# A change to a kernel

A Trainium2 kernel in raw Bass. Each change is traced through the code before it is run; then its result is given, and at the end why.

## The inputs

From the reference program:

~~~python
kernel_name = 'mk_adj_ffn_d1_adj_r2_1a37ab'
_drawn_inputs = setup_inputs
def setup_inputs(seed: int=0):
    np.random.seed(seed)
    _w = jnp.asarray
    def _rec_inputs():
        import jax
        import jax.numpy as jnp
        _gk = jax.random.key(seed)
        x = -0.0002422 + 1 * jax.random.normal(jax.random.fold_in(_gk, 1), (128, 128, 128), jnp.float32)
        _a = jax.random.bernoulli(jax.random.fold_in(_gk, 2), 0.125, (128, 128, 128))
        _a = jnp.logical_or(_a, jnp.swapaxes(_a, -1, -2))
        _a = jnp.logical_or(_a, jnp.eye(128, dtype=bool))
        adj = _a.astype(jnp.int32)
        return (x, adj)
    x, adj = _rec_inputs()
    def _L0_gnn_setup():
        import jax, jax.numpy as jnp
        import numpy as np
        NEG_INF = -9000000000000000.0
        LEAKY_SLOPE = 0.2
        key = jax.random.key(seed)
        k1, k2, k3, k4, k5, k6 = jax.random.split(key, 6)
        B, N, D = (256, 200, 128)
        hidden = jax.random.normal(k1, (B, N, D), dtype=jnp.float32)
        adj = jax.random.randint(k2, (B, N, N), 0, 5, dtype=jnp.int32)
        a0 = jax.random.normal(k3, (D,), dtype=jnp.float32)
        a1 = jax.random.normal(k4, (D,), dtype=jnp.float32)
        a2 = jax.random.normal(k5, (D,), dtype=jnp.float32)
        a3 = jax.random.normal(k6, (D,), dtype=jnp.float32)
        return {'hidden': hidden, 'adj': adj, 'a0': a0, 'a1': a1, 'a2': a2, 'a3': a3}
    _L0_gnn_all = _L0_gnn_setup()
    _L0_gnn_in = {k: v for k, v in _L0_gnn_all.items() if k in ('a0', 'a1', 'a2', 'a3')}
    del _L0_gnn_all
    def _L0_ffn_setup():
        import jax, jax.numpy as jnp
        import numpy as np
        D_MODEL = 128
        N_EXPERTS = 16
        HIDDEN = 256
        SCALE = 0.02
        key = jax.random.key(seed)
        ks = jax.random.split(key, 5)
        x = jax.random.normal(ks[0], (4, 4096, D_MODEL), dtype=jnp.float32)
        gate_w = jax.random.normal(ks[1], (D_MODEL, N_EXPERTS), dtype=jnp.float32) * SCALE
        gate_b = jnp.zeros((N_EXPERTS,), dtype=jnp.float32)
        w1 = jax.random.normal(ks[2], (N_EXPERTS, D_MODEL, HIDDEN), dtype=jnp.float32) * SCALE
        w2 = jax.random.normal(ks[3], (N_EXPERTS, D_MODEL, HIDDEN), dtype=jnp.float32) * SCALE
        w3 = jax.random.normal(ks[4], (N_EXPERTS, HIDDEN, D_MODEL), dtype=jnp.float32) * SCALE
        return {'x': x, 'gate_w': gate_w, 'gate_b': gate_b, 'w1': w1, 'w2': w2, 'w3': w3}
    _L0_ffn_all = _L0_ffn_setup()
    _L0_ffn_in = {k: v for k, v in _L0_ffn_all.items() if k in ('gate_w', 'gate_b', 'w1', 'w2', 'w3')}
    del _L0_ffn_all
    return {'x': x, 'adj': adj, 'L0_gnn_a0': _L0_gnn_in['a0'], 'L0_gnn_a1': _L0_gnn_in['a1'], 'L0_gnn_a2': _L0_gnn_in['a2'], 'L0_gnn_a3': _L0_gnn_in['a3'], 'L0_ffn_gate_w': _L0_ffn_in['gate_w'], 'L0_ffn_gate_b': _L0_ffn_in['gate_b'], 'L0_ffn_w1': _L0_ffn_in['w1'], 'L0_ffn_w2': _L0_ffn_in['w2'], 'L0_ffn_w3': _L0_ffn_in['w3']}
def setup_inputs(seed=0):
    import zlib
    import numpy as np
    out = dict(_drawn_inputs(seed))
    spreads = {'L0_ffn_gate_b': (0.0, 0.8)}
    factors = {'L0_ffn_gate_w': 8.0, 'L0_ffn_w1': 8.0, 'L0_ffn_w2': 8.0, 'L0_ffn_w3': 8.0}
    for name, (base, spread) in spreads.items():
        noise = np.random.default_rng([zlib.crc32(name.encode()), seed]).standard_normal(out[name].shape)
        drawn = base * np.exp(spread * noise) if base else spread * noise
        out[name] = jnp.asarray(drawn.astype(out[name].dtype))
    for name, factor in factors.items():
        out[name] = (out[name] * factor).astype(out[name].dtype)
    return out
~~~

## The kernel

This version passes the check below. Parts that the changes do not touch are left out, as marked.

~~~python
import concourse.bass as bass
from concourse import mybir
from contextlib import ExitStack
def gnn_then_moe(nc: bass.Bass, x, adj, a0, a1, a2, a3, gate_w, gate_b, w1, w2, w3, out):
    f32, bf16, i32, u32, u16 = (mybir.dt.float32, mybir.dt.bfloat16, mybir.dt.int32, mybir.dt.uint32,
                                mybir.dt.uint16)
    ALU, ACT, AX = mybir.AluOpType, mybir.ActivationFunctionType, mybir.AxisListType.X
    ds = bass.ds
    P = 128
    B, N, D = x.shape
    E, _, H = w1.shape
    K = 4
    T = 4
    G = B // T
    C = T * D
    TOP = 2
    EPS = 1e-5
    SLOPE = 0.2
    ROOT = 2.0 ** 28
    SQUARES = 2
    TOKENS = B * N
    HC = H // P
    ROW = D + 6
    ROW2 = ROW + D
    RSTD, SHIFT, G0, SLOT1, G1, DEST = range(D, ROW)
    GATE = [G0, G1]
    W2 = 2 * P
    EW = 2 * H + HC * D
    UNIT = 1024
    AREA = 18 * UNIT
    IDLE = AREA - 3 * W2
    ROWS = E // 2 * AREA
    UP = 2 * H
    S = 12
    SURE = (TOKENS - E * (W2 - 1)) // W2
    PAIRS = TOKENS // W2 - SURE
    TILES = SURE + E // 2 + PAIRS
    TURNS_EACH = TILES // S
    BITS = 18
    MARK = 1 << BITS
    NOWHERE = 1 << 26
    EARLY = G - 6
    EARLY_TURNS = (EARLY * T * P - E * (W2 - 1)) // W2 // S
    LAST = 5
    def spread(a, b):
        n, k = len(a) + len(b), len(a)
        return [a[(i + 1) * k // n - 1] if (i + 1) * k // n > i * k // n else b[i - i * k // n] for i in range(n)]
    wholes = [("whole", i) for i in range(SURE)]
    lones = [("lone", i) for i in range(E // 2)]
    mixed = [("mixed", i) for i in range(PAIRS)]
    first = EARLY_TURNS * S
    TILE = wholes[:first] + spread(mixed[:-LAST], spread(lones, wholes[first:])) + mixed[-LAST:]
    COPIES = [sum({"whole": 1, "lone": 0, "mixed": 2}[TILE[i][0]] for i in range(j % S, j + 1, S))
              for j in range(TILES)]
    HB, SB, XQ = 4, 6, 6
    T2 = 2 * T
    first_list = nc.dram_tensor("first_list", (ROWS, ROW), f32, kind="Internal").ap()
    second_list = nc.dram_tensor("second_list", (ROWS, ROW2), f32, kind="Internal").ap()
    x_v = x.rearrange("b n d -> n b d")
    adj_v = adj.rearrange("b n m -> n b m")
    table_row = nc.dram_tensor("table_row", (P, TOP), i32, kind="Internal").ap()
    out_rows = out.rearrange("b n d -> (b n) d")
    ctx = ExitStack()
    with ctx:
        def sb(name, shape, dt=f32):
            return ctx.enter_context(nc.sbuf_tensor(name, shape, dt))
        def pb(name, shape, dt=f32):
            return ctx.enter_context(nc.psum_tensor(name, shape, dt))
        def sem(name):
            return ctx.enter_context(nc.semaphore(name))
        X = sb("X", [P, XQ, C])
        wts = sb("wts", [P, E * EW])
        ident = sb("ident", [P, P])
        late = sb("late", [P, max((3 * K + 6) * C, S * 2 * UP)])
        hTa = late[:, (2 * K + 6) * C:(3 * K + 6) * C].rearrange("p (k c) -> p k c", k=K), \
            late[:, 0:K * C].rearrange("p (k c) -> p k c", k=K)
        score = late[:, K * C:(K + 1) * C]
        prob = late[:, (K + 1) * C:(K + 3) * C].rearrange("p (q c) -> p q c", q=2)
        adjt = late[:, (K + 3) * C:(K + 5) * C].bitcast(i32).rearrange("p (q c) -> p q c", q=2)
        adjb = late[:, (K + 5) * C:(K + 6) * C].bitcast(bf16)[:, 0:C]
        pen = late[:, (K + 6) * C:(2 * K + 6) * C].bitcast(bf16).rearrange("p (q k c) -> p q k c", q=2, k=K)
        minusb = sb("minusb", [P, P], bf16)
        stats = sb("stats", [P, 2, 2, T, 3])
        veps = sb("veps", [P, 2, 2, T])
        norm = sb("norm", [P, 2, 2, T, 2])
        shift = sb("shift", [P, SQUARES])
        minus_half = sb("minus_half", [P, 2, T])
        negmean = sb("negmean", [P, 2, T])
        h = sb("h", [P, HB, C])
        hT = sb("hT", [P, 2, C])
        acol = sb("acol", [P, K])
        probT = sb("probT", [P, C])
        negmax = sb("negmax", [P, 2, T])
        unused = sb("unused", [P, T])
        rowsum = sb("rowsum", [P, 2, T])
        rinv = sb("rinv", [P, 2, T])
        stage = sb("stage", [P, SB, T * ROW])
        x1T = sb("x1T", [P, C])
        mean = sb("mean", [P, P])
        gwc = sb("gwc", [P, E])
        scaled = sb("scaled", [P, T, E])
        gwt = sb("gwt", [P, E])
        gbias = sb("gbias", [P, E])
        logit = sb("logit", [P, T, E])
        best = sb("best", [P, T2, 8])
        bestix = sb("bestix", [P, T2, 8], u32)
        eiota = sb("eiota", [P, E])
        onehot = sb("onehot", [P, 2, T2, TOP * E], bf16)
        takensum = sb("takensum", [P, TOP * E])
        before = sb("before", [P, TOP * E], bf16)
        hit = sb("hit", [P, T2, TOP * E])
        nine = sb("nine", [P, E])
        up = sb("up", [P, E])
        upr = sb("upr", [P, E])
        odd = sb("odd", [P, E])
        base = sb("base", [P, TOP * E], bf16)
        unit = sb("unit", [P, P], bf16)
        slot = sb("slot", [P, SB, T], i32)
        gap = sb("gap", [P, 2, T2])
        e2 = sb("e2", [P, 2, T2])
        den = sb("den", [P, T2])
        dest = sb("dest", [P, B], i32)
        lower = sb("lower", [P, P], bf16)
        ones = sb("ones", [P, P], bf16)
        count = sb("count", [P, TOP, E])
        count_i = sb("count_i", [P, TOP, E], i32)
        full_i = sb("full_i", [P, TOP, E], i32)
        half_i = sb("half_i", [P, TOP, E], i32)
        units_i = sb("units_i", [P, TOP, E], i32)
        seq = sb("seq", [P, TOP, 3 * E])
        skip = sb("skip", [P, TOP, 3 * E])
        zeroE = sb("zeroE", [P, 3 * E])
        entry = sb("entry", [P, 3 * E])
        sign = sb("sign", [P, TOP, 3, E])
        place = sb("place", [P, TOP, 3, E])
        upto = sb("upto", [P, TOP, 3 * E])
        tileno = sb("tileno", [P, 1])
        parity_i = sb("parity_i", [P, 1], i32)
        swap = sb("swap", [P, 1])
        past = sb("past", [P, TOP, 3 * E])
        behind = sb("behind", [P, TOP, 3 * E])
        within = sb("within", [P, TOP, 3 * E])
        within2 = sb("within2", [P, TOP, 3 * E])
        within3 = sb("within3", [P, TOP, 3 * E])
        within4 = sb("within4", [P, TOP, 3 * E])
        mine = sb("mine", [P, TOP, 3 * E])
        myword = sb("myword", [P, TOP, 3 * E])
        which = sb("which", [P, TOP])
        idle = sb("idle", [P, TOP])
        word = sb("word", [P, TOP])
        table = sb("table", [P, TOP], i32)
        table_i = sb("table_i", [1, P, TOP], i32)
        steps_f = sb("steps_f", [P, TOP, E])
        lone_i = sb("lone_i", [P, TOP, E], i32)
        early = sb("early", [P, TOP, E])
        ecount_i = sb("ecount_i", [P, E], i32)
        efull_i = sb("efull_i", [P, E], i32)
        eupto = sb("eupto", [P, E])
        epast = sb("epast", [P, E])
        ebehind = sb("ebehind", [P, E])
        ewhich = sb("ewhich", [P, 1])
        ewithin = sb("ewithin", [P, E])
        estep = sb("estep", [P, E])
        eword = sb("eword", [P, E])
        emine = sb("emine", [P, E])
        emyword = sb("emyword", [P, E])
        etable = sb("etable", [P, 1])
        etable_i = sb("etable_i", [1, P], i32)
        fstart = sb("fstart", [P, TOP, E])
        left = sb("left", [1, S])
        left_f = sb("left_f", [1, S])
        real_i = sb("real_i", [1, S], i32)
        padrow = sb("padrow", [P, TOP, E], i32)
        padf = sb("padf", [P, TOP, E])
        pads = sb("pads", [P, TOP, E])
        padding = sb("padding", [P, 2, ROW2])
        TURNS = 4
        xin = sb("xin", [P, S, 2, ROW2])
        we = late[:, 0:S * 2 * UP].rearrange("p (u a c) -> p u a c", u=S, a=2)
        xT = sb("xT", [P, 2, W2])
        silu = sb("silu", [P, 2, HC * W2])
        hid = sb("hid", [P, 2, HC * W2])
        bank = [pb(f"bank{i}", [P, 512]) for i in range(4)]
        psS = pb("psS", [P, T, K * D])
        psT, psE, psO, psL = bank
        psG = [psS[:, 0, :], psS[:, 1, :]]
        psU = [psS[:, 2, :], psS[:, 3, :]]
        psX = [bank[0], bank[1]]
        psY = [bank[2], bank[3]]
        s_const = sem("s_const")
        s_const2 = sem("s_const2")
        s_base = sem("s_base")
        s_small = sem("s_small")
        s_x = [sem(f"s_xg{i}") for i in range(XQ)]
        s_adj = [sem(f"s_adj{i}") for i in range(2)]
        s_turn2 = sem("s_turn2")
        s_turn = sem("s_turn")
        s_w = sem("s_w")
        s_st1 = sem("s_st1")
        s_ve = sem("s_ve")
        s_rs = sem("s_rs")
        s_sh = sem("s_sh")
        s_neg = sem("s_neg")
        s_h = sem("s_h")
        s_hTp = sem("s_hTp")
        s_hT = sem("s_hT")
        s_hTa = sem("s_hTa")
        s_S = sem("s_S")
        s_adjb = sem("s_adjb")
        s_pen = sem("s_pen")
        s_squares = sem("s_squares")
        s_sel = sem("s_sel")
        s_nm = sem("s_nm")
        s_leaky = sem("s_leaky")
        s_prob = sem("s_prob")
        s_probTp = sem("s_probTp")
        s_probT = sem("s_probT")
        s_O = sem("s_O")
        s_rinv = sem("s_rinv")
        s_x1 = sem("s_x1")
        s_st2 = sem("s_st2")
        s_x1Tp = sem("s_x1Tp")
        s_x1T = sem("s_x1T")
        s_wmean = sem("s_wmean")
        s_gwc = sem("s_gwc")
        s_scaled = sem("s_scaled")
        s_L = sem("s_L")
        s_logit = sem("s_logit")
        s_best = sem("s_best")
        s_bestix = sem("s_bestix")
        s_dest = sem("s_dest")
        s_oh = sem("s_oh")
        s_cum = sem("s_cum")
        s_tsum = sem("s_tsum")
        s_before = sem("s_before")
        s_hit = sem("s_hit")
        s_gap = sem("s_gap")
        s_e2 = sem("s_e2")
        s_den = sem("s_den")
        s_g1 = sem("s_g1")
        s_g2 = sem("s_g2")
        s_slot = sem("s_slot")
        s_scat = [sem(f"s_scat{i}") for i in range(SB)]
        s_pad = sem("s_pad")
        s_count = sem("s_count")
        s_mid = sem("s_mid")
        s_padrow = sem("s_padrow")
        s_real = sem("s_real")
        s_tab = sem("s_tab")
        s_tabw = sem("s_tabw")
        s_table = sem("s_table")
        s_counted = sem("s_counted")
        s_ecount = sem("s_ecount")
        s_etab = sem("s_etab")
        s_etabT = sem("s_etabT")
        s_etable = sem("s_etable")
        s_lone = sem("s_lone")
        s_par = sem("s_par")
        s_padded = [sem(f"s_padded{r}") for r in range(TOP)]
        s_in = [sem(f"s_in{i}") for i in range(S)]
        s_we = [sem(f"s_we{i}") for i in range(S)]
        s_xn = [sem(f"s_xn{i}") for i in range(TURNS)]
        s_xTp = [sem(f"s_xTp{i}") for i in range(TURNS)]
        s_xT = [sem(f"s_xT{i}") for i in range(TURNS)]
        s_G = [sem(f"s_G{i}") for i in range(TURNS)]
        s_U = [sem(f"s_U{i}") for i in range(TURNS)]
        s_silu = [sem(f"s_silu{i}") for i in range(TURNS)]
        s_hid = [sem(f"s_hid{i}") for i in range(TURNS)]
        s_Y = [sem(f"s_Y{i}") for i in range(TURNS)]
        s_y = [sem(f"s_y{i}") for i in range(TURNS)]
        s_z = [sem(f"s_z{i}") for i in range(S)]
        CONSTS = 12
        AT = 2 * T * E
        def stage_v(p):
            return stage[:, p, :].rearrange("p (t c) -> p t c", t=T)
        def stage_pair(j):
            return stage[:, ds(2 * j % SB, 2), :].rearrange("p a (t c) -> p (a t) c", t=T)
        def wait(eng, s, value):
            if not isinstance(value, int) or value > 0:
                eng.wait_ge(s, value)
        def wait_apart(eng, *waits):
            waits = [(s, v if isinstance(v, int) else eng.snap(v)) for s, v in waits]
            eng.wait_ge(s_const, CONSTS)
            for s, value in waits:
                wait(eng, s, value)
        LAST_LAG = 6
        def steps(body):
            for s in range(-1, G + LAST_LAG):
                body(s, lambda lag: 0 <= s - lag < G)
        def to_send(s):
            if s < G + 2:
                return range(max(s - 7, 0), max(s - 6, 0))
            return {G + 2: range(0), G + 3: range(G - 5, G - 3), G + 4: range(G - 3, G - 2)}.get(s, range(G - 2, G))
        def pair(s, lag):
            return (s - lag) // 2 if 0 < s - lag < G and (s - lag) % 2 else None
        def norms(s):
            return slice(0 if s + 1 < G else 1, 2 if 0 <= s - 4 < G else 1)
        def tiles(eng, body, ahead, r, turns=1, between=None):
            first, end = r * TILES, (r + 1) * TILES
            def fixed(j):
                body(j // S, j % S, lambda d: first <= j + d < end)
            at, last = first // S + turns, (end - 2) // S
            for j in range(first - ahead, at * S):
                fixed(j)
                if between:
                    between(j)
            with eng.Fori(at, last) as n:
                for u in range(S):
                    body(n, u, lambda d: True)
            for j in range(last * S, end + 1):
                fixed(j)
        def wait_in(eng, n, u, d):
            wait(eng, s_in[(u + d) % S], (n + (u + d) // S + 1) * 32)
        def done(eng, sems, n, u, d):
            wait(eng, sems[(u + d) % TURNS], n * (S // TURNS) + (u + d) // TURNS + 1)
        block = ctx.enter_context(nc.Block())
        @block.sync
        def _(sp):
            def load_x(g):
                wait(sp, s_x1, g - XQ + 1)
                sp.dma_start(X[:, g % XQ, :].rearrange("p (t d) -> p t d", t=T),
                             x_v[:, ds(g * T, T), :]).then_inc(s_x[g % XQ], 16)
            def load_adj(g):
                wait(sp, s_squares, g - 1)
                sp.dma_start(adjt[:, g % 2, :].rearrange("p (t d) -> p t d", t=T),
                             adj_v[:, ds(g * T, T), :]).then_inc(s_adj[g % 2], 16)
            def load_expert(e):
                sp.dma_start(wts[:, ds(e * EW, H)], w1[ds(e, 1), :, :].rearrange("e d h -> d (e h)")
                             ).then_inc(s_w, 16)
                sp.dma_start(wts[:, ds(e * EW + H, H)], w2[ds(e, 1), :, :].rearrange("e d h -> d (e h)")
                             ).then_inc(s_w, 16)
                sp.dma_start(wts[:, ds(e * EW + 2 * H, HC * D)].rearrange("p (c o) -> p c o", c=HC),
                             w3[ds(e, 1), :, :].rearrange("e (c p) o -> p (e c) o", p=P)).then_inc(s_w, 16)
            load_x(0)
            load_adj(0)
            load_x(1)
            for k, a in enumerate((a0, a1, a2, a3)):
                sp.dma_start(acol[:, k:k + 1], a.rearrange("(d o) -> d o", o=1)).then_inc(s_small, 16)
            sp.dma_start(gwt[:, :], gate_w).then_inc(s_small, 16)
            sp.dma_start(gbias[:, :], gate_b.partition_broadcast(P)).then_inc(s_small, 16)
            for g in range(G):
                if g > 0:
                    load_adj(g)
                if g + 2 < G:
                    load_x(g + 2)
                if 0 <= g - 2 < E:
                    load_expert(g - 2)
                if g == E + 2:
                    sp.wait_ge(s_pad, 2)
                    for r, rows, width in ((0, first_list, ROW), (1, second_list, ROW2)):
                        sp.dma_start(rows[IDLE:IDLE + W2, :].rearrange("(p k) c -> p k c", k=2), padding[:, :, 0:width]
                                     ).then_inc(s_padded[r], 16)
            def early_word(r, j):
                return sp.value_load(etable_i[0:1, ds(2 * j, 1)])
            def unit_word(r, i):
                return sp.value_load(table_i[0:1, ds(i, 1), r])
            def whole_word(r, j):
                return unit_word(r, 2 * j)
            def lone_word(r, e):
                return sp.value_load(lone_i[0:1, r, e:e + 1])
            def rows_of(word):
                return nc.s_assert_within(word & (MARK - 1), 0, ROWS - W2,
                                          skip_runtime_bounds_check_because="places lie in their area")
            def copy_weights(word, u, a):
                e = (word >> BITS) & (E - 1)
                sp.dma_start(we[:, u, a, :], wts[:, ds(e * EW, UP)]).then_inc(s_we[u], 16)
            LISTS = ((first_list, ROW), (second_list, ROW2))
            def load_rows(r, word, u, a):
                rows, width = LISTS[r]
                sp.dma_start(xin[:, u, a, 0:width], rows[ds(rows_of(word), P), :]).then_inc(s_in[u], 16)
            def load_whole(r, word, u):
                rows, width = LISTS[r]
                sp.dma_start(xin[:, u, :, 0:width],
                             rows[ds(rows_of(word), W2), :].rearrange("(k p) c -> p k c", p=P)
                             ).then_inc(s_in[u], 16)
                sp.sem_inc(s_in[u], 16)
                copy_weights(word, u, 0)
            def load_tile(r, j):
                kind, i = TILE[j]
                u = j % S
                wait(sp, s_z[u], (r * TURNS_EACH + j // S) * 32)
                if kind == "whole":
                    load_whole(r, whole_word(r, i), u)
                for a in range(2):
                    if kind == "lone":
                        load_rows(r, lone_word(r, 2 * i + a), u, a)
                    if kind == "mixed":
                        word = unit_word(r, 2 * SURE + 2 * i + a)
                        load_rows(r, word, u, a)
                        copy_weights(word, u, a)
            def load_whole_turns(r, word_of):
                with sp.Fori(r * TURNS_EACH + 1, r * TURNS_EACH + EARLY_TURNS) as n:
                    for u in range(S):
                        sp.wait_ge(s_z[u], n * 32)
                        sp.sem_inc(s_turn, 1)
                        load_whole(r, word_of(r, (n - r * TURNS_EACH) * S + u), u)
            for i in range(SB):
                sp.wait_ge(s_scat[i], len(range(i, EARLY, SB)) * T * 16)
            sp.wait_ge(s_w, 3 * E * 16)
            sp.wait_ge(s_etable, 1)
            for u in range(S):
                load_whole(0, early_word(0, u), u)
            load_whole_turns(0, early_word)
            for i in range(SB):
                sp.wait_ge(s_scat[i], len(range(i, G, SB)) * T * 16)
            sp.wait_ge(s_table, 16)
            sp.wait_ge(s_lone, 1)
            sp.wait_ge(s_padded[0], (E + 1) * 16)
            sp.wait_ge(s_real, 1)
            for j in range(EARLY_TURNS * S, TILES - S):
                load_tile(0, j)
            real = [sp.value_load(real_i[0:1, u:u + 1], min_val=(TURNS_EACH - 1) * 32, max_val=TURNS_EACH * 32)
                    for u in range(S - LAST, S)]
            for j in range(TILES - S, TILES):
                load_tile(0, j)
            for u in range(S - LAST):
                sp.wait_ge(s_z[u], TURNS_EACH * 32)
            for u in range(LAST):
                sp.wait_ge(s_z[S - LAST + u], real[u])
                sp.sem_inc(s_turn, 1)
            for j in range(S):
                load_tile(1, j)
            load_whole_turns(1, whole_word)
            sp.wait_ge(s_padded[1], (E + 1) * 16)
            for j in range(EARLY_TURNS * S, TILES):
                load_tile(1, j)
            for u in range(S):
                sp.wait_ge(s_z[u], 2 * TURNS_EACH * 32)
        @block.gpsimd
        def _(pool):
            nc.gpsimd.memset(ident[:, :], 0.0).then_inc(s_const2, 1)
            nc.gpsimd.memset(ones[:, :], 1.0).then_inc(s_const2, 1)
            nc.gpsimd.memset(minus_half[:, :, :], -0.5).then_inc(s_const, 1)
            nc.gpsimd.memset(before[:, :], 0.0).then_inc(s_const, 1)
            for k in range(SQUARES):
                nc.gpsimd.memset(shift[:, k:k + 1], -ROOT * (k + 1)).then_inc(s_const, 1)
            nc.gpsimd.memset(zeroE[:, :], 0.0).then_inc(s_const, 1)
            nc.gpsimd.memset(padding[:, :, :], 0.0).then_inc(s_const2, 1)
            nc.gpsimd.iota(eiota[:, :], [[1, E]], base=0, channel_multiplier=0,
                           allow_small_or_imprecise_dtypes=True).then_inc(s_const, 1)
            nc.gpsimd.iota(tileno[:, :], [[0, 1]], base=0, channel_multiplier=1,
                           allow_small_or_imprecise_dtypes=True).then_inc(s_const, 1)
            nc.gpsimd.iota(entry[:, :], [[1, 3 * E]], base=0, channel_multiplier=0,
                           allow_small_or_imprecise_dtypes=True).then_inc(s_const2, 1)
            nc.gpsimd.iota(nine[:, :], [[9, E]], base=0, channel_multiplier=0,
                           allow_small_or_imprecise_dtypes=True).then_inc(s_const2, 1)
            nc.gpsimd.iota(odd[:, :], [[0, E // 2], [1, 2]], base=0, channel_multiplier=0,
                           allow_small_or_imprecise_dtypes=True).then_inc(s_const2, 1)
            nc.gpsimd.iota(dest[:, :], [[N, B]], base=0, channel_multiplier=1).then_inc(s_const, 1)
            nc.gpsimd.iota(parity_i[:, :], [[0, 1]], base=0, channel_multiplier=1).then_inc(s_par, 1)
            nc.gpsimd.memset(unit[:, :], 0.0).then_inc(s_const2, 1)
            pool.wait_ge(s_const2, 7)
            nc.gpsimd.memset(unit[0:1, :], float(UNIT)).then_inc(s_const, 1)
            nc.gpsimd.affine_select(out=ident[:, :], in_=ident[:, :], compare_op=ALU.not_equal, fill=1.0,
                                    base=0, pattern=[[-1, P]], channel_multiplier=1).then_inc(s_const, 1)
            nc.gpsimd.affine_select(out=lower[:, :], in_=ones[:, :], compare_op=ALU.is_gt, fill=0.0,
                                    base=0, pattern=[[1, P]], channel_multiplier=-1).then_inc(s_const, 1)
            nc.gpsimd.memset(padding[:, :, SLOT1:SLOT1 + 1].bitcast(i32), NOWHERE).then_inc(s_pad, 1)
            nc.gpsimd.memset(padding[:, :, DEST:DEST + 1].bitcast(i32), NOWHERE).then_inc(s_pad, 1)
            nc.gpsimd.memset(takensum[:, :], 0.0).then_inc(s_const, 1)
            def step(s, on):
                if on(5):
                    g = s - 5
                    wait(pool, s_scat[g % SB], g // SB * (T * 16))
                    pool.wait_ge(s_sh, s + 1)
                    nc.gpsimd.tensor_copy(stage_v(g % SB)[:, :, DEST].bitcast(i32), dest[:, ds(g * T, T)]
                                          ).then_inc(s_dest, 1)
                    nc.gpsimd.tensor_copy(stage_v(g % SB)[:, :, RSTD:SHIFT + 1], norm[:, (s + 1) % 2, 1, :, :]
                                          ).then_inc(s_dest, 1)
                if s < G + 4:
                    ln, b = norms(s), s % 2
                    wait(pool, s_st1, min(s + 2, G))
# ... lines 473 to 503 left out
            def first_out(n, u, on):
                if on(-1):
                    done(pool, s_y, n, u, -1)
                    pool.sem_inc(s_turn2, 1)
                    u = (u - 1) % S
                    for k in range(2):
                        pool.indirect_dma_start(
                            second_list[:, :],
                            bass.IndirectOffsetOnAxis(ap=xin[:, u, k, SLOT1:SLOT1 + 1].bitcast(i32), axis=0),
                            xin[:, u, k, :], None, bounds_check=ROWS - 1, oob_is_err=False
                        ).then_inc(s_z[u], 16)
            def second_out(n, u, on):
                if on(-1):
                    done(pool, s_y, n, u, -1)
                    pool.sem_inc(s_turn2, 1)
                    u = (u - 1) % S
                    for k in range(2):
                        pool.indirect_dma_start(
                            out_rows[:, :],
                            bass.IndirectOffsetOnAxis(ap=xin[:, u, k, DEST:DEST + 1].bitcast(i32), axis=0),
                            xin[:, u, k, 0:D], None, bounds_check=TOKENS - 1, oob_is_err=False
                        ).then_inc(s_z[u], 16)
# ... lines 526 to 530 left out
        def _(act):
            act.wait_ge(s_const, CONSTS)
            nc.scalar.activation(unused[:, :], minus_half[:, 0, :], ACT.Exp)
            def step(s, on):
                b = s % 2
                if on(0):
# ... lines 537 to 539 left out
                    wait(act, s_S, s - 1)
                    for k in range(SQUARES):
                        last = nc.scalar.activation(pen[:, s % 2, k, :], adjt[:, s % 2, :], ACT.Square,
                                                    scale=ROOT, bias=shift[:, k:k + 1])
# ... lines 544 to 588 left out
            def tile(n, u, on):
                w = u % 2
                if on(0):
                    done(act, s_hid, n, u, -2)
                    done(act, s_G, n, u, 0)
                    nc.scalar.activation(silu[:, w, :], psG[w], ACT.Silu).then_inc(s_silu[u % TURNS], 1)
                if on(1):
                    done(act, s_U, n, u, -1)
                    done(act, s_xTp, n, u, 1)
                    nc.scalar.activation(xT[:, 1 - w, :], psX[1 - w][:, 0:W2], ACT.Copy
                                         ).then_inc(s_xT[(u + 1) % TURNS], 1)
            def pad(r, rows, width, e):
                row = act.value_load(padrow[0:1, r, e:e + 1], min_val=0, max_val=ROWS - P)
                act.dma_start(rows[ds(row, P), :], padding[:, 0, 0:width]).then_inc(s_padded[r], 16)
# ... lines 603 to 620 left out
        def _(dve):
            v = nc.vector
            def constants():
                dve.wait_ge(s_const, CONSTS)
                for r in range(TOP):
                    v.tensor_scalar(sign[:, r, 0, :], odd[:, :], -2.0, 1.0, ALU.mult, ALU.add).then_inc(s_base, 1)
# ... lines 627 to 646 left out
            def places():
                dve.wait_ge(s_par, 1)
                dve.wait_ge(s_base, 9)
                link(v.tensor_scalar(parity_i[:, :], parity_i[:, :], 1, W2.bit_length() - 1, ALU.bitwise_and,
                                     ALU.logical_shift_left))
                v.tensor_scalar(swap[:, :], parity_i[:, :], -float(W2), None, ALU.add)
                link(v.scalar_tensor_tensor(nine[:, :], eiota[:, :], float(MARK), upr[:, :], ALU.mult, ALU.add))
                for r in range(TOP):
                    for a in (0, 1):
                        v.scalar_tensor_tensor(place[:, r, a, :], odd[:, :], swap[:, 0:1], nine[:, :], ALU.mult, ALU.add)
                    last = v.scalar_tensor_tensor(place[:, r, 2, :], odd[:, :], -float(P), nine[:, :], ALU.mult, ALU.add)
                link(last)
            links = [0]
            def link(ins):
                links[0] += 1
                ins.then_inc(s_mid, 1)
                dve.wait_ge(s_mid, links[0])
            def two_stats(b, ln, t, rows):
                return v.bn_stats(stats[:, b, ln, t:t + 2, :].rearrange("p t c -> p (t c)"), rows)
# ... lines 666 to 683 left out
            def step(s, on):
# ... lines 685 to 760 left out
                if on(0):
                    dve.wait_ge(s_adjb, s + 1)
                    wait(dve, s_S, s - 1)
                    for k in range(SQUARES, K):
                        last = v.tensor_scalar(pen[:, s % 2, k, :], adjb, float(k + 1), ROOT * ROOT,
                                               ALU.not_equal, ALU.mult)
# ... lines 767 to 893 left out
        def _(pe):
            mm = nc.tensor.matmul
            pe.wait_ge(s_const, CONSTS)
            def step(s, on):
                def turn_rows():
                    pe.wait_ge(s_h, s + 1)
                    wait(pe, s_hT, s)
                    for t in range(T):
                        last = nc.tensor.transpose(psT[:, t * D:(t + 1) * D], h[:, s % HB, t * D:(t + 1) * D],
                                                   ident[:, :])
                    last.then_inc(s_hTp, 1)
# ... lines 905 to 951 left out
                if pair(s, 5) is not None:
# ... lines 953 to 958 left out
                    LE = TOP * E
# ... lines 960 to 984 left out
            def expert(word):
                return (word >> BITS) & (E - 1)
            def experts_early(r, j):
                return [expert(pe.value_load(etable_i[0:1, ds(2 * j, 1)]))] * 2
            def experts_whole(r, j):
                return [expert(pe.value_load(table_i[0:1, ds(2 * j, 1), r]))] * 2
            def experts_of(r, j):
                kind, i = TILE[j]
                if kind == "lone":
                    return [2 * i, 2 * i + 1]
                if kind == "mixed":
                    return [expert(pe.value_load(table_i[0:1, ds(2 * SURE + 2 * i + a, 1), r])) for a in range(2)]
                return (experts_whole if r or j >= EARLY_TURNS * S else experts_early)(r, i)
            def weights_whole(r, n, u):
                wait(pe, s_we[u], (r * COPIES[TILES - S + u] + n - r * TURNS_EACH + 1) * 16)
                return [(we[:, u, 0, :], slice(0, W2))]
            def weights_of(r, j):
                kind, i = TILE[j]
                u, halves = j % S, (slice(0, P), slice(P, W2))
                if kind == "whole":
                    wait(pe, s_we[u], (r * COPIES[TILES - S + u] + COPIES[j]) * 16)
                    return [(we[:, u, 0, :], slice(0, W2))]
                if kind == "mixed":
                    wait(pe, s_we[u], (r * COPIES[TILES - S + u] + COPIES[j]) * 16)
                    return [(we[:, u, a, :], halves[a]) for a in range(2)]
                return [(wts[:, e * EW:e * EW + UP], halves[a]) for a, e in enumerate((2 * i, 2 * i + 1))]
# ... lines 1011 to 1047 left out
            def tile_at(r, j):
                tile(r, r * TURNS_EACH + j // S, j % S,
                     (lambda: weights_of(r, j)) if 0 <= j < TILES else None,
                     (lambda: experts_of(r, j - 1)) if j > 0 else None, j + 1 < TILES)
# ... lines 1052 to 1066 left out
_INS = ['x', 'adj', 'L0_gnn_a0', 'L0_gnn_a1', 'L0_gnn_a2', 'L0_gnn_a3', 'L0_ffn_gate_w', 'L0_ffn_gate_b',
        'L0_ffn_w1', 'L0_ffn_w2', 'L0_ffn_w3']
_OUTS = [((128, 128, 128), 'float32')]
def kernel(**inputs):
# ... lines 1071 to 1076 left out
    for name in _INS:
        a = _np.ascontiguousarray(inputs[name])
        arrays[f"in_{name}_dram"] = a
        args.append(nc.dram_tensor(f"in_{name}_dram", a.shape, _mybir.dt.from_np(a.dtype), kind="ExternalInput").ap())
    for i, (shape, dtype) in enumerate(_OUTS):
        dt = _mybir.dt.from_np(_np.dtype(dtype))
        args.append(nc.dram_tensor(f"out_{i}_dram", shape, dt, kind="ExternalOutput").ap())
# ... lines 1084 to 1088 left out
~~~

## The check

Each version is built for the chip and then run in the instruction-level simulator with its race detector on. The run must end, and the outputs must be finite and agree with the reference within bounds. A version can fail by a data race, a semaphore race, a deadlock, NaN or inf, wrong values, a read of memory that it has not written, or a refusal by the build. The simulator fills memory that was never written with NaN and refuses most reads of bytes that still belong to an earlier tile. The race detector takes semaphore waits and drains, with what follows from them, as order. Queue order serves between TensorE's matmuls and transposes, except in the row-tile case below; on another engine it does not order a compute instruction's write after an earlier compute instruction's read, whatever the distance. It also counts as data races, when nothing orders them, two engines on one PSUM bank and 32-partition quadrant, reads included; two matmuls from different row tiles of one tiling mode into one bank and quadrant; and two Pool instructions in which different Q7 cores both read or both write the same 16 partitions, the cores being counted from each operand's start partition. A wait on an engine's compute instruction covers its earlier compute instructions. Most reads of SBUF or PSUM bytes last written under another tensor's name are refused, padding included.

## Change 1, to the kernel above

~~~diff
--- before.py
+++ after.py
@@ -17,7 +17,7 @@
     EPS = 1e-5
     SLOPE = 0.2
     ROOT = 2.0 ** 28
-    SQUARES = 2
+    SQUARES = 1
     TOKENS = B * N
     HC = H // P
     ROW = D + 6
~~~

### Trace

1. The diff has one hunk: `SQUARES = 2` becomes `SQUARES = 1`. It reaches these places:
 - `shift = sb("shift", [P, SQUARES])`, now [128, 1].
 - The Pool loop `for k in range(SQUARES)`, which memsets `shift` and increments `s_const`.
 - The ScalarE loop that writes `pen[:, s % 2, k, :]` with `ACT.Square`.
 - The VectorE loop `for k in range(SQUARES, K)`, which writes `pen` from `adjb`.

2. Shape of `shift`: the Pool loop writes column 0 with `-ROOT * (k + 1)` = -2^28. The ScalarE loop reads `bias=shift[:, k:k + 1]` only at k = 0. That is the same tensor name and the written column, so no index passes the end. The tensor shrinks by 4 bytes per partition, so space is not a concern.

3. Coverage of `pen`: previously ScalarE wrote k = 0, 1 and VectorE wrote k = 2, 3. Now ScalarE writes k = 0 and VectorE writes k = 1, 2, 3. All four planes are still written once per group, and none is written by both engines.

4. Would plane k = 1 get a usable value from VectorE? `v.tensor_scalar(pen[:, s % 2, k, :], adjb, float(k + 1), ROOT * ROOT, ALU.not_equal, ALU.mult)` gives 0 where `adjb` equals 2, else 2^56. The ScalarE form gives (2^28·adj − 2·2^28)^2, which is 0 at adj = 2 and 2^56 at adj = 1 or 3. With adj in {0, 1} the two forms differ at adj = 0: 2^58 against 2^56. Both are enormous penalties. The added instruction has the operand form of its k = 2 and k = 3 neighbours: bf16 tensor in SBUF, immediates, bf16 output in SBUF. Values do not break here.

5. Order around the extra VectorE write: `dve.wait_ge(s_adjb, s + 1)` precedes the input read, and `wait(dve, s_S, s - 1)` precedes reuse of the `pen` slot. Both waits stand before the loop and cover k = 1 too. The increments after the loops are on left-out lines, though `last` still names the final instruction in each loop, since each range is nonempty.

6. Now the increments. Each `shift` memset has `.then_inc(s_const, 1)`, so the number of increments depends on `SQUARES`, while `CONSTS = 12` is a literal. The printed `s_const` increments in the passing version are:
 - `minus_half` 1, `before` 2
 - `shift` column 0 3, `shift` column 1 4
 - `zeroE` 5, `eiota` 6, `tileno` 7, `dest` 8
 - `unit[0:1, :]` 9, `ident` affine_select 10, `lower` affine_select 11, `takensum` 12
 The sum is exactly 12, agreeing with the literal.

7. After the change, the `shift` loop runs only k = 0 and gives one increment. The sequence is then 2 before it, 3 after it, `zeroE` 4, `eiota` 5, `tileno` 6, `dest` 7, `unit` 8, `ident` 9, `lower` 10, `takensum` 11. The semaphore stops at 11.

8. Does the other constant semaphore shift as well? `pool.wait_ge(s_const2, 7)` is fed by `ident`, `ones`, `padding`, `entry`, `nine`, `odd` and `unit`: 7. None depends on `SQUARES`, so Pool passes this wait and issues its last constants, ending with `takensum`.

9. Who waits for 12? ScalarE begins with `act.wait_ge(s_const, CONSTS)`, TensorE with `pe.wait_ge(s_const, CONSTS)`, and VectorE's `constants()` with `dve.wait_ge(s_const, CONSTS)`. All three need 12 and see 11.

10. Could a left-out line supply a twelfth increment? Parts of `step` and `constants` are left out. The printed increments alone accounted for all 12 in the passing version. An additional increment elsewhere would have made 13 there, so that the wait for 12 did not cover every constant. Nothing printed points to one.

11. Following the stall: Pool's first `step` reaches `wait(pool, s_st1, min(s + 2, G))` at s = -1, which needs statistics (the name and `two_stats` tie these to VectorE). SP issues `load_x(0)`, `load_adj(0)`, `load_x(1)` and the small loads, continues with later groups, and stops at `wait(sp, s_squares, g - 1)` with g = 2 in `load_adj(2)`, a semaphore that needs the adjacency group consumed. No engine can raise `s_const` again.

12. Does anything fail earlier? Before the stall Pool writes separate constant tensors. `unit[0:1, :]` and the affine_selects follow the wait for 7, and the SP loads land in distinct buffers. The instruction removed on Pool is a plain memset, and the build meets no illegal operand. No race, NaN read or refusal precedes the stall.

13. Weighing: the pen values, coverage and slot waits all hold. The certain fault, on every schedule, is `CONSTS = 12` against 11 increments, which should leave ScalarE, VectorE and TensorE waiting at their starts. The forecast is a hang, with only an unseen `s_const` increment able to avert it.

Verdict before the run: it deadlocks (chance of passing: 3 in 100).

### Result

The version deadlocked.

~~~text
DeadlockException: Deadlock detected!
simulate(): machine quiescent with 27 timeline(s) still parked — deadlock:
  core 0 I-10197: parked on SemWait { wait: SyncWait { sync_type: semaphore, id: 100, ant_name: Some("s_const"), wait_mode: sem_ge_imm, wait_value: Some(12), wait_reg: None }, receive_overhead_ns: 12 }
  core 0 I-3829: parked on SemWait { wait: SyncWait { sync_type: semaphore, id: 115, ant_name: Some("s_st1"), wait_mode: sem_ge_imm, wait_value: Some(2), wait_reg: None }, receive_overhead_ns: 35 }
  core 0 I-5534: parked on SemWait { wait: SyncWait { sync_type: semaphore, id: 100, ant_name: Some("s_const"), wait_mode: sem_ge_imm, wait_value: Some(12), wait_reg: None }, receive_overhead_ns: 8 }
[cut]
~~~

## Trying a fix

Steps 6, 7 and 9 found this fault: both `s_const` lines of the message park at 12, while one `shift` memset leaves eleven increments. The `s_st1` line, waiting for 2, is Pool's downstream wait of step 11. `CONSTS` must follow `SQUARES`: ten fixed increments plus one per column.

~~~diff
--- before.py
+++ after.py
@@ -270,5 +270,5 @@
         s_y = [sem(f"s_y{i}") for i in range(TURNS)]
         s_z = [sem(f"s_z{i}") for i in range(S)]
-        CONSTS = 12
+        CONSTS = 10 + SQUARES
         AT = 2 * T * E
         def stage_v(p):
~~~

`CONSTS` becomes 11, which `takensum` reaches as the last of all the `s_const` increments, so every wait that names `CONSTS` still covers every constant. `SQUARES` stays at 1 and VectorE keeps its third `pen` plane. The remaining risk is a left-out line that assumes two squared planes or a fixed count on `s_pen` or `s_squares`. The printed loops increment through `last`, so the counts likely hold. Chance of passing: 91 in 100.

The patched version passed the check.

The pass confirms that eleven increments meet every `CONSTS` wait. The patch cures the fault, adds no order and keeps the change whole; it was not run on a chip. The try calls the `s_st1` line "Pool's downstream wait of step 11", but step 11's wait, `min(s + 2, G)` at s = -1, is for 1; 2 belongs to s = 0. The try also says that the printed loops increment through `last`. They only assign `last`; its increments, and so the counts on `s_pen` and `s_squares`, are on left-out lines.

## Why change 1 failed

A semaphore wait completes only if the increments in the program can reach its value. That follows from `wait_ge` and the `then_inc` calls. Before the change, the literal in `CONSTS` was right only because it happened to equal the sum for the old `SQUARES`; nothing tied the two together.

A chip would hang too. The Trainium skill's page on debugging hangs lists unsatisfiable semaphore waits among the usual causes. That outcome is not run.

The trace in hindsight. The forecast was right, and by the real cause. Steps 6, 7 and 9 decided it, and they hold. Recounted, `s_const2` has 7 increments, as step 8 says.

Step 10 inferred that left-out lines hold no further `s_const` increment; the parked waits and the pass of the patched version bear that out.

Step 11 rested partly on left-out lines for who raises `s_st1` and `s_squares`. Its Pool wait at s = -1 is for 1, while the message prints an `s_st1` wait for 2. If that line is Pool's, one group of statistics had already been produced, so VectorE may have worked before it reached `constants()`; the excerpt shows neither the instruction's engine nor where `constants()` is called. Step 13's claim that VectorE would wait at its start is therefore not shown, and in that case may be false.

The pass also supports steps 3 to 5: one ScalarE plane and three VectorE planes of `pen` meet the check.

To carry over. When a change alters the trip count of a loop whose instructions carry `then_inc`, recount all increments of that semaphore and compare the total with every literal that waits on it, here `CONSTS`.
